# A change to a kernel

A Trainium2 kernel in Tile for eight cores. Each change is traced through the code before it is run; then its result is given, and at the end why.

## The inputs

From the reference program:

~~~python
kernel_name = 'mk_prb_d2_jaxref_r8_d37282'
~~~

The reference program's inputs, by name, type and shape, before any split over the cores:

~~~text
L0_attn_x: bfloat16 [2, 512, 256]
L0_attn_wq_idx: bfloat16 [256, 2048]
L0_attn_wk_idx: bfloat16 [256, 128]
L0_attn_w_iw: bfloat16 [256, 16]
L0_attn_wq: bfloat16 [256, 2048]
L0_attn_wk: bfloat16 [256, 128]
L0_attn_wv: bfloat16 [256, 128]
L0_attn_wo: bfloat16 [2048, 256]
L0_ffn_w_router: bfloat16 [256, 8]
L0_ffn_w_gate: bfloat16 [8, 256, 512]
L0_ffn_w_up: bfloat16 [8, 256, 512]
L0_ffn_w_down: bfloat16 [8, 512, 256]
L1_attn_A_log: bfloat16 [256, 16]
L1_attn_D_skip: bfloat16 [256]
L1_attn_W_x: bfloat16 [256, 96]
L1_attn_W_dt: bfloat16 [64, 256]
L1_attn_b_dt: bfloat16 [256]
L1_ffn_w_gate: bfloat16 [256, 1024]
L1_ffn_w_up: bfloat16 [256, 1024]
L1_ffn_w_down: bfloat16 [1024, 256]
~~~

## The kernel

This version passes the check below. Lines that stand in the diff are not repeated here, as marked.

~~~python
import numpy as np
import ml_dtypes
import concourse.bass as bass
import concourse.tile as tile
from concourse import mybir
F32 = mybir.dt.float32
BF = mybir.dt.bfloat16
H16 = mybir.dt.float16
ALU = mybir.AluOpType
ACTF = mybir.ActivationFunctionType
ALL = ("core_a", "core_b", "hbm")
GRP = [list(range(8))]
NEG = -1.0e30
def input_shard_spec():
    return {
        "L0_attn_x": ("core_a", None, None),
        "L0_ffn_w_gate": (ALL, None, None),
        "L0_ffn_w_up": (ALL, None, None),
        "L0_ffn_w_down": (ALL, None, None),
        "L1_attn_A_log": (("core_b", "hbm"), None),
        "L1_attn_W_dt": (None, ("core_b", "hbm")),
        "L1_attn_b_dt": (("core_b", "hbm"),),
    }
def _tables():
    p = np.arange(128)
    eye = np.eye(128, dtype=np.float32)
    cbf = np.concatenate([eye, NEG * eye], 1).astype(ml_dtypes.bfloat16)
    sumsel = (p[:, None] // 16 == np.arange(8)[None]).astype(np.float32)
    c16 = np.concatenate([eye, sumsel], 1).astype(np.float16)
    j, r, i = np.meshgrid(np.arange(4), np.arange(4), np.arange(32), indexing="ij")
    key = (128 * j + 4 * i + r).reshape(-1)
    mask = np.stack([(key[None] > (4 * p + rr)[:, None]) for rr in range(4)]).astype(ml_dtypes.bfloat16)
    ids = np.zeros((4, 128, 2, 2, 128), np.float16)
    for dg in range(4):
        for c in range(64):
            d = 64 * dg + c
            for th in range(2):
                ids[dg, d % 128, th, d // 128, 64 * th + c] = 1.0
    return cbf, c16, eye, mask, ids.reshape(4, 128, 512)
def kernel(tc, ins, outs):
    nc = tc.nc
    out = outs[0]
    v, s, g, t_, sy = nc.vector, nc.scalar, nc.gpsimd, nc.tensor, nc.sync
    cbf_d, c16_d, eye_d, mask_d, ids_d = [nc.inline_tensor(a, name=f"tab{i}") for i, a in enumerate(_tables())]
    from contextlib import ExitStack
    with ExitStack() as st:
# ... lines 47 to 82 stand in the diff
        mhalf = W.tile([128, 4], F32, name="mhalf")
        g.memset(mhalf[:], -0.5)
        def stats(src, mv):
            st6 = R.tile([128, 6], F32, name="st6", tag="st6")
            v.bn_stats(out=st6[:], in_=src)
            v.bn_aggr(out=mv, in_=st6[:])
        def rstd(var, n, nm):
            ve = R.tile([128, n], F32, name=nm + "e", tag=f"ve{n}")
            v.tensor_scalar(out=ve[:], in0=var, scalar1=1e-5, scalar2=None, op0=ALU.add)
            rs = R.tile([128, n], F32, name=nm + "r", tag=f"rs{n}")
            g.tensor_tensor(out=rs[:], in0=ve[:], in1=mhalf[:, 0:n], op=ALU.pow)
            return rs
        def norm(dst, src, mean, rs):
            v.tensor_scalar(out=dst, in0=src, scalar1=mean, scalar2=rs, op0=ALU.subtract, op1=ALU.mult)
        xo = A.tile([128, 256], BF, name="xo")
        v.tensor_copy(xo[:], xball[:, bass.ds(r_v, 1), :].squeeze(1))
        mv1 = A.tile([128, 2], F32, name="mv1")
        stats(xo[:], mv1[:])
        rs1 = rstd(mv1[:, 1:2], 1, "ln1")
        mvb = A.tile([128, 4, 2], F32, name="mvb")
        for r in range(4):
# ... lines 104 to 121 stand in the diff
            for r in range(4):
                t_.transpose(tq[:, r, :], xnb[:, r, k * 128:(k + 1) * 128], ident16)
            dst = xb[:, k, :].rearrange("p (j r i) -> p r j i", j=4, r=4)
            src = tq[:].rearrange("p r (j i) -> p r j i", j=4)
            if k == 0:
                s.copy(out=dst, in_=src)
            else:
                v.tensor_copy(dst, src)
        xall = A.tile([128, 8, 256], H16, name="xall")
        with tc.collective(replica_groups=GRP, shared_outs=[xall[:]], sems=1, stream="g1") as cc:
# ... lines 132 to 166 stand in the diff
        alog = W.tile([128, 8], BF, name="alog")
        dsk = W.tile([128, 2], BF, name="dsk")
# ... lines 169 to 176 stand in the diff
        iw = A.tile([128, 24], F32, name="iw")
        v.tensor_copy(iw[:], lg[:])
# ... lines 179 to 204 stand in the diff
            if h % 2 == 0:
# ... lines 206 to 214 stand in the diff
        cur = ips
        for q in range(4):
            v.max(out=m8[:, q, :], in_=cur[:])
            if q < 3:
                nxt = wk0 if q % 2 == 0 else wk1
                v.match_replace(out=nxt[:], in_to_replace=m8[:, q, :], in_values=cur[:], imm_value=-3.0e38)
                cur = nxt
# ... lines 222 to 283 stand in the diff
        ex = A.tile([128, 8], F32, name="ex")
        nmx = A.tile([128, 1], F32, name="nmx")
        v.tensor_scalar(out=nmx[:], in0=mx[:, 0:1], scalar1=-1.0, scalar2=None, op0=ALU.mult)
# ... lines 287 to 354 stand in the diff
        stats(x1[:], mv2[:])
        rs2 = rstd(mv2[:, 1:2], 1, "ln2")
        xn2 = A.tile([128, 256], H16, name="xn2")
        norm(xn2[:], x1[:], mv2[:, 0:1], rs2[:])
        tp = ps("tp2", (128, 2, 128), H16)
        for k in range(2):
            t_.transpose(tp[:, k, :], xn2[:, k * 128:(k + 1) * 128], ident16)
        xn2T = A.tile([128, 2, 128], H16, name="xn2T")
        s.copy(out=xn2T[:], in_=tp[:])
        xall2 = A.tile([128, 8, 256], H16, name="xall2")
        with tc.collective(replica_groups=GRP, shared_outs=[xall2[:]], sems=1, stream="g3") as cc:
            (sem,) = cc.sems
            inc = cc.remote_dma_broadcast_einops(xall2[:], xn2T[:].rearrange("p k t -> p (k t)"), remote_sem=sem, repeat="R p f -> S p R f")
# ... lines 368 to 378 stand in the diff
                        mm(o[:, j, :], wt[:, k, gh, j, :], xn2T[:, k, :], k == 0, k == 1)
# ... lines 380 to 386 stand in the diff
        zp = ps("zp", (128, 256))
        for th in range(2):
            for k in range(2):
                mm(zp[:].rearrange("p (t r) -> p t r", r=4), wz[:, th, k, :], xt(k, th), th + k == 0, th + k == 2)
        xs = ps("xs", (128, 256))
        for th in range(2):
            for k in range(2):
                mm(xs[:].rearrange("p (t r) -> p t r", r=4), ids[:, th, k, :], xt(k, th), th + k == 0, th + k == 2)
        az = A.tile([128, 256], F32, name="az")
# ... lines 396 to 445 stand in the diff
                mm(dr[:, th * 256:(th + 1) * 256], exd[:, 8 * th + i].rearrange("p d n -> p (d n)"), dt16[:], True, True)
            for th in range(2):
                mm(ur[:, th * 256:(th + 1) * 256], exd[:, 8 * th + i].rearrange("p d n -> p (d n)"), u16[:], True, True)
            dA = R.tile([128, 512], F32, name="dA", tag="dA")
            s.activation(dA[:], dr[:], ACTF.Exp, scale=negA[:, i:i + 1])
            dB = R.tile([128, 512], BF, name="dB", tag="dB")
            if i == 0:
                v.tensor_tensor(out=dB[:], in0=ur[:], in1=bc[:, 0, :], op=ALU.mult)
            else:
# ... lines 455 to 484 stand in the diff
~~~

## The check

Each version is built for the chip and then run in the instruction-level simulator with its race detector on. The run must end, and the outputs must be finite and agree with the reference within bounds. A version can fail by a data race, a semaphore race, a deadlock, NaN or inf, wrong values, a read of memory that it has not written, or a refusal by the build. The simulator fills memory that was never written with NaN and refuses most reads of bytes that still belong to an earlier tile. Tile gives a tile its slot at its first write; tiles of one tag take their slots in the order in which the code first writes them, while other ready work may be reordered; a deadlock over slots is found when the kernel is built. The race detector takes semaphore waits and drains, with what follows from them, as order. Queue order serves between TensorE's matmuls and transposes, except in the row-tile case below; on another engine it does not order a compute instruction's write after an earlier compute instruction's read, whatever the distance. It also counts as data races, when nothing orders them, two engines on one PSUM bank and 32-partition quadrant, reads included; two matmuls from different row tiles of one tiling mode into one bank and quadrant; and two Pool instructions in which different Q7 cores both read or both write the same 16 partitions, the cores being counted from each operand's start partition. A wait on an engine's compute instruction covers its earlier compute instructions. Most reads of SBUF or PSUM bytes last written under another tensor's name are refused, padding included.

## Change 1, to the kernel above

~~~diff
--- before.py
+++ after.py
@@ -47,36 +47,43 @@
         W = st.enter_context(tc.sbuf_pool(name="w", bufs=1))
         A = st.enter_context(tc.sbuf_pool(name="a", bufs=1))
         R = st.enter_context(tc.sbuf_pool(name="rot", bufs=4))
-        PS = st.enter_context(tc.psum_pool(name="ps", bufs=6))
+        PS = st.enter_context(tc.psum_pool(name="ps", bufs=4))
+        PM = st.enter_context(tc.psum_pool(name="pm", bufs=3))
         PA = st.enter_context(tc.psum_pool(name="pa", bufs=1))
+        st.enter_context(tc.manual_schedule())
         def ps(name, shape=(128, 512), dt=F32):
             return PS.tile(list(shape), dt, name=name, tag="mm")
+        def pm(name, shape=(128, 512), dt=F32):
+            return PM.tile(list(shape), dt, name=name, tag="mo")
         def mm(o, l, r, start, stop, **k):
             return t_.matmul(o, lhsT=l, rhs=r, start=start, stop=stop, **k)
-        r_v = v.snap(v.partition_id() % 4)
-        b4_t = t_.snap((t_.partition_id() // 4) * 4)
+        def kpn(nm):
+            return ins[nm][:, :].rearrange("(k p) n -> p k n", p=128)
         xball = W.tile([128, 4, 256], BF, name="xball")
         xsrc = ins["L0_attn_x"][0].rearrange("(p r) d -> p r d", r=4)
         sy.dma_start(out=xball[:, 0:2], in_=xsrc[:, 0:2])
         s.dma_start(out=xball[:, 2:4], in_=xsrc[:, 2:4])
+        r_v = v.snap(v.partition_id() % 4)
         eye32 = W.tile([128, 128], F32, name="eye32")
         s.dma_start(out=eye32[:], in_=eye_d[:, :])
         c16 = W.tile([128, 136], H16, name="c16")
         sy.dma_start(out=c16[:], in_=c16_d[:, :])
         wsm = W.tile([128, 2, 24], BF, name="wsm")
-        s.dma_start(out=wsm[:, :, 0:16], in_=ins["L0_attn_w_iw"][:, :].rearrange("(k p) n -> p k n", p=128))
-        s.dma_start(out=wsm[:, :, 16:24], in_=ins["L0_ffn_w_router"][:, :].rearrange("(k p) n -> p k n", p=128))
+        s.dma_start(out=wsm[:, :, 0:16], in_=kpn("L0_attn_w_iw"))
+        s.dma_start(out=wsm[:, :, 16:24], in_=kpn("L0_ffn_w_router"))
+        s.preload_act_table_set("silu_and_others")
         wqi = W.tile([128, 2, 2048], BF, name="wqi")
-        wqi_d = ins["L0_attn_wq_idx"][:, :].rearrange("(k p) n -> p k n", p=128)
+        wkk = W.tile([128, 2, 384], BF, name="wkk")
         for q in range(4):
-            sy.dma_start(out=wqi[:, :, q * 512:(q + 1) * 512], in_=wqi_d[:, :, q * 512:(q + 1) * 512])
-        wkk = W.tile([128, 2, 384], BF, name="wkk")
-        sy.dma_start(out=wkk[:, :, 0:128], in_=ins["L0_attn_wk_idx"][:, :].rearrange("(k p) n -> p k n", p=128))
+            sy.dma_start(out=wqi[:, :, q * 512:(q + 1) * 512], in_=kpn("L0_attn_wq_idx")[:, :, q * 512:(q + 1) * 512])
+            if q == 1:
+                sy.dma_start(out=wkk[:, :, 0:128], in_=kpn("L0_attn_wk_idx"))
+        cbf = W.tile([128, 256], BF, name="cbf")
+        sy.dma_start(out=cbf[:], in_=cbf_d[:, :])
         r_s = sy.partition_id() % 4
         c01 = W.tile([128, 512], BF, name="c01")
         sy.dma_start(out=c01[:], in_=mask_d[bass.ds(r_s, 1), :, :].squeeze(0))
-        cbf = W.tile([128, 256], BF, name="cbf")
-        sy.dma_start(out=cbf[:], in_=cbf_d[:, :])
+        b4_t = t_.snap((t_.partition_id() // 4) * 4)
         ident16 = c16[:, 0:128]
         identbf = cbf[:, 0:128]
         negid = cbf[:, 128:256]
@@ -104,18 +111,20 @@
             stats(xball[:, r, :], mvb[:, r, :])
         rsb = rstd(mvb[:, :, 1], 4, "lnb")
         xn32 = A.tile([128, 256], F32, name="xn32")
-        with tc.high_priority():
-            norm(xn32[:], xo[:], mv1[:, 0:1], rs1[:])
+        norm(xn32[:], xo[:], mv1[:, 0:1], rs1[:])
+        w32 = W.tile([128, 2, 24], F32, name="w32")
+        v.tensor_copy(w32[:], wsm[:])
         tp = ps("tp", (128, 2, 128))
         for k in range(2):
             t_.transpose(tp[:, k, :], xn32[:, k * 128:(k + 1) * 128], eye32[:])
         xnT = A.tile([128, 2, 128], H16, name="xnT")
         s.copy(out=xnT[:], in_=tp[:])
-        xnT32 = A.tile([128, 2, 128], F32, name="xnT32")
-        v.tensor_copy(xnT32[:], tp[:])
+        s.copy(out=wkk[0:1, 0, 128:129], in_=xnT[0:1, 0, 0:1])
         xnb = A.tile([128, 4, 256], H16, name="xnb")
         for r in range(4):
             norm(xnb[:, r, :], xball[:, r, :], mvb[:, r, 0:1], rsb[:, r:r + 1])
+        xnT32 = A.tile([128, 2, 128], F32, name="xnT32")
+        v.tensor_copy(xnT32[:], tp[:])
         xb = A.tile([128, 2, 512], H16, name="xb")
         for k in range(2):
             tq = ps("tq", (128, 4, 128), H16)
@@ -132,35 +141,24 @@
             (sem,) = cc.sems
             inc = cc.remote_dma_broadcast_einops(xall[:], xnT[:].rearrange("p k t -> p (k t)"), remote_sem=sem, repeat="R p f -> S p R f")
             cc.wait_inc(sem, inc, acquire=[xall[:]])
-        def later(t):
-            s.copy(out=t, in_=xnT[0:1, 0, 0:1])
         wq = W.tile([128, 2, 2048], BF, name="wq")
-        wq_d = ins["L0_attn_wq"][:, :].rearrange("(k p) n -> p k n", p=128)
-        later(wkk[0:1, 0, 128:129])
         for q, nm in ((1, "L0_attn_wk"), (2, "L0_attn_wv")):
-            sy.dma_start(out=wkk[:, :, q * 128:(q + 1) * 128], in_=ins[nm][:, :].rearrange("(k p) n -> p k n", p=128))
-        for q in range(2):
-            sy.dma_start(out=wq[:, :, q * 1024:(q + 1) * 1024], in_=wq_d[:, :, q * 1024:(q + 1) * 1024])
+            sy.dma_start(out=wkk[:, :, q * 128:(q + 1) * 128], in_=kpn(nm))
         wge = W.tile([128, 2, 512], BF, name="wge")
         sy.dma_start(out=wge[:], in_=ins["L0_ffn_w_gate"][0].rearrange("(k p) n -> p k n", p=128))
         wue = W.tile([128, 2, 512], BF, name="wue")
         sy.dma_start(out=wue[:], in_=ins["L0_ffn_w_up"][0].rearrange("(k p) n -> p k n", p=128))
+        for q in range(4):
+            sy.dma_start(out=wq[:, :, q * 512:(q + 1) * 512], in_=kpn("L0_attn_wq")[:, :, q * 512:(q + 1) * 512])
         wde = W.tile([128, 4, 256], BF, name="wde")
         sy.dma_start(out=wde[:], in_=ins["L0_ffn_w_down"][0].rearrange("(k p) n -> p k n", p=128))
         wo = W.tile([128, 16, 256], BF, name="wo")
-        sy.dma_start(out=wo[:], in_=ins["L0_attn_wo"][:, :].rearrange("(h p) n -> p h n", p=128))
+        for q in range(2):
+            sy.dma_start(out=wo[:, 8 * q:8 * q + 8, :], in_=ins["L0_attn_wo"][1024 * q:1024 * q + 1024, :].rearrange("(h p) n -> p h n", p=128))
         wx = W.tile([128, 2, 96], BF, name="wx")
-        sy.dma_start(out=wx[:], in_=ins["L1_attn_W_x"][:, :].rearrange("(k p) n -> p k n", p=128))
+        sy.dma_start(out=wx[:], in_=kpn("L1_attn_W_x"))
         wdt = W.tile([64, 64], BF, name="wdt")
         sy.dma_start(out=wdt[:], in_=ins["L1_attn_W_dt"][:, :])
-        wg2 = W.tile([128, 2, 1024], BF, name="wg2")
-        sy.dma_start(out=wg2[:], in_=ins["L1_ffn_w_gate"][:, :].rearrange("(k p) n -> p k n", p=128))
-        wu2 = W.tile([128, 2, 1024], BF, name="wu2")
-        sy.dma_start(out=wu2[:], in_=ins["L1_ffn_w_up"][:, :].rearrange("(k p) n -> p k n", p=128))
-        wd2 = W.tile([128, 2, 4, 256], BF, name="wd2")
-        sy.dma_start(out=wd2[:], in_=ins["L1_ffn_w_down"][:, :].rearrange("(h p j) n -> p h j n", p=128, j=4))
-        ids = W.tile([128, 2, 2, 128], H16, name="ids")
-        sy.dma_start(out=ids[:], in_=ids_d[bass.ds(r_s, 1), :, :].squeeze(0).rearrange("p (h k n) -> p h k n", h=2, k=2))
         bdt = W.tile([128, 1], BF, name="bdt")
         for q in range(2):
             sy.dma_start(out=bdt[q * 64:(q + 1) * 64, :], in_=ins["L1_attn_b_dt"][:].unsqueeze(1))
@@ -169,8 +167,32 @@
         with nc.allow_non_contiguous_dma(reason="tiny tables"):
             sy.dma_start(out=alog[:], in_=ins["L1_attn_A_log"][:, :].rearrange("(i d) n -> (d n) i", i=8))
             sy.dma_start(out=dsk[:], in_=ins["L1_attn_D_skip"][:].rearrange("(k p) -> p k", p=128))
-        w32 = W.tile([128, 2, 24], F32, name="w32")
-        v.tensor_copy(w32[:], wsm[:])
+        wg2 = W.tile([128, 2, 1024], BF, name="wg2")
+        sy.dma_start(out=wg2[:], in_=kpn("L1_ffn_w_gate"))
+        wu2 = W.tile([128, 2, 1024], BF, name="wu2")
+        sy.dma_start(out=wu2[:], in_=kpn("L1_ffn_w_up"))
+        ids = W.tile([128, 2, 2, 128], H16, name="ids")
+        sy.dma_start(out=ids[:], in_=ids_d[bass.ds(r_s, 1), :, :].squeeze(0).rearrange("p (h k n) -> p h k n", h=2, k=2))
+        wd2 = W.tile([128, 2, 4, 256], BF, name="wd2")
+        sy.dma_start(out=wd2[:], in_=ins["L1_ffn_w_down"][:, :].rearrange("(h p j) n -> p h j n", p=128, j=4))
+        def proj_mm(wt, q, nm):
+            o = ps(nm)
+            for hh in range(4):
+                h = 4 * q + hh
+                for k in range(2):
+                    mm(o[:, hh * 128:(hh + 1) * 128], wt[:, k, h * 128:(h + 1) * 128], xnT[:, k, :], k == 0, k == 1)
+            return o
+        def evac(eng, dst, src):
+            if eng == "s":
+                s.copy(out=dst, in_=src)
+            else:
+                v.tensor_copy(dst, src)
+        qiT = A.tile([128, 2048], H16, name="qiT")
+        kiT = A.tile([128, 512], H16, name="kiT")
+        def qi(q, eng):
+            o = proj_mm(wqi, q, "qi")
+            evac(eng, qiT[:, q * 512:(q + 1) * 512], o[:])
+        qi(0, "s")
         lg = PA.tile([128, 24], F32, name="lg", tag="pa0")
         for k in range(2):
             mm(lg[:], xnT32[:, k, :], w32[:, k, :], k == 0, k == 1)
@@ -179,26 +201,14 @@
         diag = A.tile([128, 16, 128], H16, name="diag")
         for h in range(16):
             g.tensor_scalar(out=diag[:, h, :], in0=ident16, scalar1=iw[:, h:h + 1], scalar2=1.0, op0=ALU.mult, op1=ALU.mult)
-        def proj(wt, dst, nm, engs):
-            for q in range(4):
-                o = ps(nm)
-                for hh in range(4):
-                    h = 4 * q + hh
-                    for k in range(2):
-                        mm(o[:, hh * 128:(hh + 1) * 128], wt[:, k, h * 128:(h + 1) * 128], xnT[:, k, :], k == 0, k == 1)
-                if engs[q] == "s":
-                    s.copy(out=dst[:, q * 512:(q + 1) * 512], in_=o[:])
-                else:
-                    v.tensor_copy(dst[:, q * 512:(q + 1) * 512], o[:])
-        qiT = A.tile([128, 2048], H16, name="qiT")
-        kiT = A.tile([128, 512], H16, name="kiT")
         o = ps("ki")
         for k in range(2):
             mm(o[:], wkk[:, k, 0:128], xb[:, k, :], k == 0, k == 1)
         s.copy(out=kiT[:], in_=o[:])
-        proj(wqi, qiT, "qi", "svsv")
+        qi(1, "v")
         ips = PA.tile([128, 512], F32, name="ips", tag="pa0")
-        for h in range(16):
+        rls = {}
+        def L(h):
             o = ps("L")
             mm(o[:], qiT[:, h * 128:(h + 1) * 128], kiT[:], True, True)
             rl = R.tile([128, 512], H16, name="rl", tag="rl")
@@ -206,9 +216,17 @@
                 s.activation(rl[:], o[:], ACTF.Relu)
             else:
                 v.tensor_scalar(out=rl[:], in0=o[:], scalar1=0.0, scalar2=None, op0=ALU.max)
-            mm(ips[:], diag[:, h, :], rl[:], h == 0, h == 15)
-            if h == 8:
-                mm(ips[:], negid, c01[:], False, False)
+            rls[h] = rl
+        L(0)
+        L(1)
+        qi(2, "s")
+        L(2)
+        qi(3, "v")
+        mm(ips[:], negid, c01[:], True, False)
+        for h in range(16):
+            mm(ips[:], diag[:, h, :], rls[h][:], False, h == 15)
+            if h + 3 < 16:
+                L(h + 3)
         m8 = A.tile([128, 4, 8], F32, name="m8")
         wk0 = A.tile([128, 512], F32, name="wk0")
         wk1 = A.tile([128, 512], F32, name="wk1")
@@ -222,62 +240,86 @@
         m01 = A.tile([128, 512], BF, name="m01")
         v.scalar_tensor_tensor(out=m01[:], in0=ips[:], scalar=m8[:, 3, 7:8], in1=c01[:], op0=ALU.is_ge, op1=ALU.is_gt)
         pT = A.tile([128, 4, 16, 128], BF, name="pT")
-        for j in range(1, 4):
-            g.memset(pT[:, j, :, 0:32 * j], 0.0)
         vaug = A.tile([128, 4, 129], BF, name="vaug")
         g.memset(vaug[:, :, 128:129], 1.0)
         kT = A.tile([128, 512], H16, name="kT")
+        qT = A.tile([128, 2048], H16, name="qT")
+        hT = A.tile([128, 4, 1024], BF, name="hT")
+        def unit(u, direct):
+            gg, ht = divmod(u, 4)
+            og = pm("eg")
+            ou = pm("eu")
+            for o, wt in ((og, wge), (ou, wue)):
+                for k in range(2):
+                    mm(o[:], wt[:, k, ht * 128:(ht + 1) * 128], xall[:, 4 * gg:4 * gg + 4, k * 128:(k + 1) * 128], k == 0, k == 1)
+            sg = R.tile([128, 512], BF, name="sg", tag="hh")
+            s.activation(sg[:], og[:], ACTF.Silu)
+            dst = hT[:, ht, gg * 512:(gg + 1) * 512]
+            if direct:
+                v.tensor_tensor(out=dst, in0=ou[:], in1=sg[:], op=ALU.mult)
+            else:
+                us = R.tile([128, 512], BF, name="eus", tag="us")
+                s.copy(out=us[:], in_=ou[:])
+                g.tensor_tensor(out=dst, in0=us[:], in1=sg[:], op=ALU.mult)
+        def qp(q, eng):
+            o = proj_mm(wq, q, "q")
+            evac(eng, qT[:, q * 512:(q + 1) * 512], o[:])
         o = ps("k")
         for k in range(2):
             mm(o[:], wkk[:, k, 128:256], xb[:, k, :], k == 0, k == 1)
         s.copy(out=kT[:], in_=o[:])
-        qT = A.tile([128, 2048], H16, name="qT")
-        proj(wq, qT, "q", "ssss")
+        for u in range(5):
+            unit(u, False)
+            if u < 4:
+                qp(u, "sssv"[u])
+        for j in range(1, 4):
+            g.memset(pT[:, j, :, 0:32 * j], 0.0)
         o = ps("v")
         for j in range(4):
             for k in range(2):
                 mm(o[:, j * 128:(j + 1) * 128], xb[:, k, j * 128:(j + 1) * 128], wkk[:, k, 256:384], k == 0, k == 1)
-        s.copy(out=vaug[:, :, 0:128], in_=o[:].rearrange("p (j d) -> p j d", j=4))
-        scale = float(128 ** -0.5)
-        HG = [4, 4, 8, 16]
-        qv = qT[:].rearrange("p (h t) -> p h t", h=16)
-        for j in range(4):
-            n = 128 - 32 * j
-            for h0 in range(0, 16, HG[j]):
-                nh = HG[j]
-                o = ps("S")
-                ov = o[:, 0:nh * n].rearrange("p (h t) -> p h t", h=nh)
-                mm(ov, kT[:, j * 128:(j + 1) * 128], qv[:, h0:h0 + nh, 32 * j:128], True, True)
-                s.activation(pT[:, j, h0:h0 + nh, 32 * j:128], ov, ACTF.Exp, scale=scale)
+        v.tensor_copy(vaug[:, :, 0:128], o[:].rearrange("p (j d) -> p j d", j=4))
         mt = ps("mt", (128, 4, 128), BF)
         for j in range(4):
             t_.transpose(mt[:, j, :], m01[:, j * 128:(j + 1) * 128], identbf)
         mT = A.tile([128, 4, 128], BF, name="mT")
         v.tensor_copy(mT[:], mt[:])
-        for h0 in (0, 8):
-            for j in range(4):
-                pv = pT[:, j, h0:h0 + 8, 32 * j:128]
-                eng = g if j == 3 else v
-                eng.tensor_tensor(out=pv, in0=pv, in1=mT[:, j, 32 * j:128].unsqueeze(1).broadcast_to([128, 8, 128 - 32 * j]), op=ALU.mult)
-        on = A.tile([128, 16, 128], BF, name="on")
-        rden = A.tile([128, 16], F32, name="rden")
-        oT = A.tile([128, 16, 128], BF, name="oT")
-        x1p = PA.tile([128, 256], F32, name="x1p", tag="pa1")
-        for h0 in range(0, 16, 3):
-            nh = min(3, 16 - h0)
-            o = ps("o", (128, 3, 129))
-            for hh in range(nh):
-                for j in range(4):
-                    mm(o[:, hh, :], pT[:, j, h0 + hh, :], vaug[:, j, :], j == 0, j == 3)
-            v.reciprocal(out=rden[:, h0:h0 + nh], in_=o[:, 0:nh, 128])
-            v.tensor_tensor(out=on[:, h0:h0 + nh, :], in0=o[:, 0:nh, 0:128], in1=rden[:, h0:h0 + nh].unsqueeze(2).broadcast_to([128, nh, 128]), op=ALU.mult)
-        for q in range(4):
-            o = ps("oT", (128, 4, 128), BF)
-            for hh in range(4):
-                t_.transpose(o[:, hh, :], on[:, 4 * q + hh, :], identbf)
-            s.copy(out=oT[:, 4 * q:4 * q + 4, :], in_=o[:])
-            for hh in range(4):
-                mm(x1p[:], oT[:, 4 * q + hh, :], wo[:, 4 * q + hh, :], q + hh == 0, False)
+        for u in range(5, 8):
+            unit(u, True)
+        s.preload_act_table_set("natural_log_exp_and_others")
+        scale = float(128 ** -0.5)
+        qv = qT[:].rearrange("p (h t) -> p h t", h=16)
+        ys = A.tile([128, 8, 256], BF, name="ys")
+        def S(j, h0, nh):
+            n = 128 - 32 * j
+            o = ps("S")
+            ov = o[:, 0:nh * n].rearrange("p (h t) -> p h t", h=nh)
+            mm(ov, kT[:, j * 128:(j + 1) * 128], qv[:, h0:h0 + nh, 32 * j:128], True, True)
+            s.activation(pT[:, j, h0:h0 + nh, 32 * j:128], ov, ACTF.Exp, scale=scale)
+        def keep(j, h0, nh, eng):
+            pv = pT[:, j, h0:h0 + nh, 32 * j:128]
+            eng.tensor_tensor(out=pv, in0=pv, in1=mT[:, j, 32 * j:128].unsqueeze(1).broadcast_to([128, nh, 128 - 32 * j]), op=ALU.mult)
+        def down(q, eng):
+            o = pm("ey", (128, 2, 256))
+            for hh in range(2):
+                Rr = 2 * q + hh
+                for ht in range(4):
+                    mm(o[:, hh, :], hT[:, ht, Rr * 128:(Rr + 1) * 128], wde[:, ht, :], ht == 0, ht == 3)
+            evac(eng, ys[:, 2 * q:2 * q + 2, :], o[:])
+        for hf_ in range(2):
+            b0 = 8 * hf_
+            S(0, b0, 4)
+            S(0, b0 + 4, 4)
+            keep(0, b0, 8, v)
+            down(2 * hf_, "v")
+            S(1, b0, 4)
+            S(1, b0 + 4, 4)
+            keep(1, b0, 8, v)
+            S(2, b0, 8)
+            keep(2, b0, 8, v)
+            down(2 * hf_ + 1, "v")
+            S(3, b0, 8)
+            keep(3, b0, 8, v)
         rt = iw[:, 16:24]
         mx = A.tile([128, 8], F32, name="mx")
         v.max(out=mx[:], in_=rt)
@@ -287,68 +329,83 @@
         s.activation(ex[:], rt, ACTF.Exp, bias=nmx[:])
         comb = A.tile([128, 8], F32, name="comb")
         csum = A.tile([128, 1], F32, name="csum")
-        v.scalar_tensor_tensor(out=comb[:], in0=rt, scalar=mx[:, 1:2], in1=ex[:], op0=ALU.is_ge, op1=ALU.mult)
-        v.tensor_reduce(out=csum[:], in_=comb[:], axis=mybir.AxisListType.X, op=ALU.add)
         crec = A.tile([128, 1], F32, name="crec")
-        v.reciprocal(out=crec[:], in_=csum[:])
-        v.tensor_scalar(out=comb[:], in0=comb[:], scalar1=crec[:], scalar2=None, op0=ALU.mult)
         dcomb = A.tile([128, 8, 128], BF, name="dcomb")
-        for e in range(8):
-            g.tensor_scalar(out=dcomb[:, e, :], in0=identbf, scalar1=comb[:, e:e + 1], scalar2=1.0, op0=ALU.mult, op1=ALU.mult)
-        hT = A.tile([128, 4, 1024], BF, name="hT")
-        ys = A.tile([128, 8, 256], BF, name="ys")
-        for gg in range(2):
-            for ht in range(4):
-                og = ps("eg")
-                ou = ps("eu")
-                for o, wt in ((og, wge), (ou, wue)):
-                    for k in range(2):
-                        mm(o[:], wt[:, k, ht * 128:(ht + 1) * 128], xall[:, 4 * gg:4 * gg + 4, k * 128:(k + 1) * 128], k == 0, k == 1)
-                sg = R.tile([128, 512], BF, name="sg", tag="hh")
-                s.activation(sg[:], og[:], ACTF.Silu)
-                v.tensor_tensor(out=hT[:, ht, gg * 512:(gg + 1) * 512], in0=ou[:], in1=sg[:], op=ALU.mult)
-            for q in range(2 * gg, 2 * gg + 2):
-                o = ps("ey", (128, 2, 256))
-                for hh in range(2):
-                    Rr = 2 * q + hh
-                    for ht in range(4):
-                        mm(o[:, hh, :], hT[:, ht, Rr * 128:(Rr + 1) * 128], wde[:, ht, :], ht == 0, ht == 3)
-                s.copy(out=ys[:, 2 * q:2 * q + 2, :], in_=o[:])
+        negA = A.tile([128, 8], F32, name="negA")
+        s.activation(negA[:], alog[:], ACTF.Exp)
         yr = A.tile([128, 8, 256], BF, name="yr")
         with tc.collective(replica_groups=GRP, shared_outs=[yr[:]], sems=1, stream="g2") as cc:
             (sem,) = cc.sems
             inc = cc.remote_dma_broadcast_einops(yr[:], ys[:], remote_sem=sem, rearrange="R p S f -> S p R f")
             cc.wait_inc(sem, inc, acquire=[yr[:]])
         exd = W.tile([128, 16, 8, 16], H16, name="exd")
+        wxr = W.tile([128, 2, 2, 8, 16], BF, name="wxr")
+        wxT = W.tile([64, 2, 128], BF, name="wxT")
+        wz = W.tile([128, 2, 2, 128], H16, name="wz")
+        bdt32 = A.tile([128, 1], F32, name="bdt32")
+        dmat = A.tile([128, 2, 256], H16, name="dmat")
+        dskf = A.tile([128, 2], F32, name="dskf")
         g.tensor_copy(exd[:], ident16.rearrange("p (i d) -> p i d", d=8).unsqueeze(3).broadcast_to([128, 16, 8, 16]))
-        wxr = W.tile([128, 2, 2, 8, 16], BF, name="wxr")
         for k in range(2):
             g.tensor_copy(wxr[:, k], wx[:, k, 64:96].rearrange("p (q n) -> p q n", q=2).unsqueeze(2).broadcast_to([128, 2, 8, 16]))
-        wxT = W.tile([64, 2, 128], BF, name="wxT")
-        o = ps("wxt", (64, 2, 128), BF)
+        o = pm("wxt", (64, 2, 128), BF)
         for k in range(2):
             t_.transpose(o[:, k, :], wx[:, k, 0:64], identbf)
         s.copy(out=wxT[:], in_=o[:])
-        wz = W.tile([128, 2, 2, 128], H16, name="wz")
         g.memset(wz[:], 0.0)
-        o = ps("wz", (128, 2, 64))
+        g.memset(dmat[:], 0.0)
+        o = pm("wz", (128, 2, 64))
         for k in range(2):
             mm(o[:, k, :], wxT[:, k, :], wdt[:], True, True)
         for th in range(2):
             s.copy(out=wz[:, th, :, 64 * th:64 * th + 64], in_=o[:])
-        negA = A.tile([128, 8], F32, name="negA")
-        s.activation(negA[:], alog[:], ACTF.Exp)
         v.tensor_scalar(out=negA[:], in0=negA[:], scalar1=-1.0, scalar2=None, op0=ALU.mult)
-        bdt32 = A.tile([128, 1], F32, name="bdt32")
         v.tensor_copy(bdt32[:], bdt[:])
-        dmat = A.tile([128, 2, 256], H16, name="dmat")
-        g.memset(dmat[:], 0.0)
-        dskf = A.tile([128, 2], F32, name="dskf")
         v.tensor_copy(dskf[:], dsk[:])
         for k in range(2):
             v.tensor_scalar(out=dmat[:, k, k * 128:(k + 1) * 128], in0=ident16, scalar1=dskf[:, k:k + 1], scalar2=None, op0=ALU.mult)
+        on = A.tile([128, 16, 128], BF, name="on")
+        rden = A.tile([128, 16], F32, name="rden")
+        oT = A.tile([128, 16, 128], BF, name="oT")
+        x1p = PA.tile([128, 256], F32, name="x1p", tag="pa0")
+        def PV(h0, nh):
+            o = ps("o", (128, 3, 129))
+            for hh in range(nh):
+                for j in range(4):
+                    mm(o[:, hh, :], pT[:, j, h0 + hh, :], vaug[:, j, :], j == 0, j == 3)
+            v.reciprocal(out=rden[:, h0:h0 + nh], in_=o[:, 0:nh, 128])
+            v.tensor_tensor(out=on[:, h0:h0 + nh, :], in0=o[:, 0:nh, 0:128], in1=rden[:, h0:h0 + nh].unsqueeze(2).broadcast_to([128, nh, 128]), op=ALU.mult)
+        def T(q):
+            o = pm("oT", (128, 4, 128), BF)
+            for hh in range(4):
+                t_.transpose(o[:, hh, :], on[:, 4 * q + hh, :], identbf)
+            s.copy(out=oT[:, 4 * q:4 * q + 4, :], in_=o[:])
+        def WO(q):
+            for hh in range(4):
+                mm(x1p[:], oT[:, 4 * q + hh, :], wo[:, 4 * q + hh, :], q + hh == 0, q + hh == 6)
+        PV(0, 3)
+        PV(3, 3)
+        PV(6, 2)
+        T(0)
+        PV(8, 3)
+        T(1)
+        WO(0)
+        PV(11, 3)
+        WO(1)
+        PV(14, 2)
+        v.scalar_tensor_tensor(out=comb[:], in0=rt, scalar=mx[:, 1:2], in1=ex[:], op0=ALU.is_ge, op1=ALU.mult)
+        v.tensor_reduce(out=csum[:], in_=comb[:], axis=mybir.AxisListType.X, op=ALU.add)
+        v.reciprocal(out=crec[:], in_=csum[:])
+        v.tensor_scalar(out=comb[:], in0=comb[:], scalar1=crec[:], scalar2=None, op0=ALU.mult)
         for e in range(8):
-            mm(x1p[:], dcomb[:, e, :], yr[:, e, :], False, e == 7)
+            v.tensor_scalar(out=dcomb[:, e, :], in0=identbf, scalar1=comb[:, e:e + 1], scalar2=None, op0=ALU.mult)
+        T(2)
+        T(3)
+        s.preload_act_table_set("silu_and_others")
+        WO(2)
+        for e in range(8):
+            mm(x1p[:], dcomb[:, e, :], yr[:, e, :], False, False)
+        WO(3)
         x1 = A.tile([128, 256], F32, name="x1")
         v.tensor_tensor(out=x1[:], in0=x1p[:], in1=xo[:], op=ALU.add)
         mv2 = A.tile([128, 2], F32, name="mv2")
@@ -368,11 +425,11 @@
             cc.wait_inc(sem, inc, acquire=[xall2[:]])
         wg2v = wg2[:].rearrange("p k (h q j) -> p k h j q", h=2, j=4)
         wu2v = wu2[:].rearrange("p k (h q j) -> p k h j q", h=2, j=4)
-        hf = A.tile([128, 2, 4, 128], F32, name="hf")
-        ha = A.tile([128, 2, 4, 128], F32, name="ha")
+        hf = A.tile([128, 2, 4, 128], H16, name="hf")
+        ha = A.tile([128, 2, 4, 128], H16, name="ha")
         for gh in range(2):
-            og = ps("fg", (128, 4, 128))
-            ou = ps("fu", (128, 4, 128))
+            og = pm("fg", (128, 4, 128))
+            ou = pm("fu", (128, 4, 128))
             for o, wt in ((og, wg2v), (ou, wu2v)):
                 for j in range(4):
                     for k in range(2):
@@ -380,7 +437,12 @@
             sg = R.tile([128, 4, 128], F32, name="sg2", tag="dA")
             s.activation(sg[:], og[:], ACTF.Silu)
             v.tensor_tensor(out=hf[:, gh], in0=ou[:], in1=sg[:], op=ALU.mult)
+        s.preload_act_table_set("natural_log_exp_and_others")
+        for gh in range(2):
             s.activation(ha[:, gh], hf[:, gh], ACTF.Abs)
+        M = A.tile([128, 2, 2, 128], H16, name="M")
+        N = A.tile([128, 2, 2, 128], H16, name="N")
+        hs = A.tile([128, 2, 4, 128], BF, name="hs")
         def xt(k, th=None):
             lo, hi = (0, 128) if th is None else (64 * th, 64 * th + 64)
             return xall2[:, bass.ds(b4_t, 4), k * 128 + lo:k * 128 + hi].rearrange("p r t -> p t r")
@@ -396,50 +458,31 @@
         s.activation(az[:], zp[:], ACTF.Abs, bias=bdt32[:])
         s.activation(az[:], az[:], ACTF.Exp, scale=-1.0)
         s.activation(az[:], az[:], ACTF.Ln, bias=1.0)
+        bc = A.tile([128, 2, 512], BF, name="bc")
+        bo = []
+        for q in range(2):
+            o = pm("bcr")
+            for k in range(2):
+                mm(o[:].rearrange("p (t r) -> p t r", r=4), wxr[:, k, q].rearrange("p d n -> p (d n)"), xt(k), k == 0, k == 1)
+            bo.append(o)
+        s.copy(out=bc[:, 0, :], in_=bo[0][:])
+        for gh in range(2):
+            v.tensor_tensor(out=M[:, gh], in0=ha[:, gh, 0:2, :], in1=ha[:, gh, 2:4, :], op=ALU.max)
+            v.tensor_tensor(out=N[:, gh], in0=ha[:, gh, 0:2, :], in1=ha[:, gh, 2:4, :], op=ALU.min)
         z = A.tile([128, 256], F32, name="z")
         v.tensor_scalar(out=z[:], in0=zp[:], scalar1=bdt32[:], scalar2=0.0, op0=ALU.add, op1=ALU.max)
         dt16 = A.tile([128, 256], H16, name="dt16")
         v.tensor_tensor(out=dt16[:], in0=z[:], in1=az[:], op=ALU.add)
         u16 = A.tile([128, 256], H16, name="u16")
         v.tensor_tensor(out=u16[:], in0=xs[:], in1=dt16[:], op=ALU.mult)
-        bc = A.tile([128, 2, 512], BF, name="bc")
-        for q in range(2):
-            o = ps("bcr")
-            for k in range(2):
-                mm(o[:].rearrange("p (t r) -> p t r", r=4), wxr[:, k, q].rearrange("p d n -> p (d n)"), xt(k), k == 0, k == 1)
-            s.copy(out=bc[:, q, :], in_=o[:])
-        def ffn_tail():
-            M = A.tile([128, 2, 2, 128], F32, name="M")
-            N = A.tile([128, 2, 2, 128], F32, name="N")
-            for gh in range(2):
-                v.tensor_tensor(out=M[:, gh], in0=ha[:, gh, 0:2, :], in1=ha[:, gh, 2:4, :], op=ALU.max)
-                v.tensor_tensor(out=N[:, gh], in0=ha[:, gh, 0:2, :], in1=ha[:, gh, 2:4, :], op=ALU.min)
-            v.tensor_tensor(out=M[:, :, 0, :], in0=M[:, :, 0, :], in1=M[:, :, 1, :], op=ALU.min)
-            v.tensor_tensor(out=N[:, :, 0, :], in0=N[:, :, 0, :], in1=N[:, :, 1, :], op=ALU.max)
-            v.tensor_tensor(out=M[:, :, 0, :], in0=M[:, :, 0, :], in1=N[:, :, 0, :], op=ALU.max)
-            hs = A.tile([128, 2, 4, 128], BF, name="hs")
-            for gh in range(2):
-                v.tensor_tensor(out=ha[:, gh], in0=ha[:, gh], in1=M[:, gh, 0, :].unsqueeze(1).broadcast_to([128, 4, 128]), op=ALU.is_ge)
-                g.tensor_tensor(out=hs[:, gh], in0=hf[:, gh], in1=ha[:, gh], op=ALU.mult)
-            fps = PA.tile([128, 256], F32, name="fps", tag="pa1")
-            for k in range(2):
-                mm(fps[:], xn2T[:, k, :], dmat[:, k, :], k == 0, False)
-            for gh in range(2):
-                for j in range(4):
-                    mm(fps[:], hs[:, gh, j, :], wd2[:, gh, j, :], False, gh == 1 and j == 3)
-            fo = A.tile([128, 256], BF, name="fo")
-            v.tensor_tensor(out=fo[:], in0=fps[:], in1=x1[:], op=ALU.add)
-            fall = A.tile([128, 8, 256], BF, name="fall")
-            with tc.collective(replica_groups=GRP, shared_outs=[fall[:]], sems=1, stream="g4") as cc:
-                (sem,) = cc.sems
-                inc = cc.remote_dma_broadcast_einops(fall[:], fo[:], remote_sem=sem, repeat="R p f -> S p R f")
-                cc.wait_inc(sem, inc, acquire=[fall[:]])
-            return fall
-        fall = ffn_tail()
         yp = PA.tile([128, 2, 4, 32], F32, name="yp", tag="pa0")
         fin = A.tile([128, 2, 4, 256], BF, name="fin")
-        first = True
-        for i in range(8):
+        fo = A.tile([128, 256], BF, name="fo")
+        fall = A.tile([128, 8, 256], BF, name="fall")
+        yos = [A.tile([128, 128], BF, name=f"yo{a}") for a in range(2)]
+        yalls = [A.tile([128, 8, 128], BF, name=f"yall{a}") for a in range(2)]
+        tiles = {}
+        def rep(i):
             dr = ps("dr")
             ur = ps("ur")
             for th in range(2):
@@ -455,30 +498,74 @@
                 us = R.tile([128, 512], BF, name="us", tag="us")
                 s.copy(out=us[:], in_=ur[:])
                 g.tensor_tensor(out=dB[:], in0=us[:], in1=bc[:, 0, :], op=ALU.mult)
+            tiles[i] = (dA, dB)
+        def scan(i):
+            dA, dB = tiles[i]
             hh = R.tile([128, 512], BF, name="hh", tag="hh")
             v.tensor_tensor_scan(out=hh[:], data0=dA[:], data1=dB[:], initial=0.0, op0=ALU.mult, op1=ALU.add)
+            return hh
+        def ysum(i, hh):
             hc = R.tile([128, 512], BF, name="hc", tag="hc")
             v.tensor_tensor(out=hc[:], in0=hh[:], in1=bc[:, 1, :], op=ALU.mult)
             hv = hc[:].rearrange("p (t r) -> p r t", r=4)
             a, ii = divmod(i, 4)
             for r in range(4):
-                mm(yp[:, a, r, 8 * ii:8 * ii + 8], hv[:, r, :], c16[:, 128:136], first, True, skip_group_check=True)
-                first = False
-            if ii == 3:
-                yo = A.tile([128, 128], BF, name=f"yo{a}")
-                s.copy(out=yo[:], in_=yp[:, a].rearrange("p r d -> p (r d)"))
-                yall = A.tile([128, 8, 128], BF, name=f"yall{a}")
-                with tc.collective(replica_groups=GRP, shared_outs=[yall[:]], sems=1, stream=f"g5{a}") as cc:
-                    (sem,) = cc.sems
-                    inc = cc.remote_dma_broadcast_einops(yall[:], yo[:], remote_sem=sem, repeat="R p f -> S p R f")
-                    cc.wait_inc(sem, inc, acquire=[yall[:]])
-                for b in range(2):
-                    for r in range(4):
-                        (g if a == 0 else v).tensor_tensor(
-                            out=fin[:, b, r, :].rearrange("p (g d) -> p g d", g=4)[:, :, 32 * a:32 * a + 32],
-                            in0=fall[:, 4 * b + r, :].rearrange("p (g d) -> p g d", g=4)[:, :, 32 * a:32 * a + 32],
-                            in1=yall[:, 4 * b:4 * b + 4, r * 32:(r + 1) * 32],
-                            op=ALU.add,
-                        )
-        for b in range(2):
-            sy.dma_start(out=out[b].rearrange("(p r) d -> p r d", r=4), in_=fin[:, b])
+                mm(yp[:, a, r, 8 * ii:8 * ii + 8], hv[:, r, :], c16[:, 128:136], i + r == 0, True, skip_group_check=True)
+        def send(a):
+            s.copy(out=yos[a][:], in_=yp[:, a].rearrange("p r d -> p (r d)"))
+            with tc.collective(replica_groups=GRP, shared_outs=[yalls[a][:]], sems=1, stream=f"g5{a}") as cc:
+                (sem,) = cc.sems
+                inc = cc.remote_dma_broadcast_einops(yalls[a][:], yos[a][:], remote_sem=sem, repeat="R p f -> S p R f")
+                cc.wait_inc(sem, inc, acquire=[yalls[a][:]])
+        def final(a):
+            for b in range(2):
+                v.tensor_tensor(
+                    out=fin[:, b].rearrange("p r (g d) -> p r g d", g=4)[:, :, :, 32 * a:32 * a + 32],
+                    in0=fall[:, 4 * b:4 * b + 4, :].rearrange("p r (g d) -> p r g d", g=4)[:, :, :, 32 * a:32 * a + 32],
+                    in1=yalls[a][:, 4 * b:4 * b + 4, :].rearrange("p g (r d) -> p r g d", r=4),
+                    op=ALU.add,
+                )
+                if a == 1:
+                    (sy if b == 0 else s).dma_start(out=out[b].rearrange("(p r) d -> p r d", r=4), in_=fin[:, b])
+        fps = pm("fps", (128, 256))
+        def ffn1():
+            v.tensor_tensor(out=M[:, :, 0, :], in0=M[:, :, 0, :], in1=M[:, :, 1, :], op=ALU.min)
+            v.tensor_tensor(out=N[:, :, 0, :], in0=N[:, :, 0, :], in1=N[:, :, 1, :], op=ALU.max)
+            v.tensor_tensor(out=M[:, :, 0, :], in0=M[:, :, 0, :], in1=N[:, :, 0, :], op=ALU.max)
+            for gh in range(2):
+                v.tensor_tensor(out=ha[:, gh], in0=ha[:, gh], in1=M[:, gh, 0, :].unsqueeze(1).broadcast_to([128, 4, 128]), op=ALU.is_ge)
+                v.tensor_tensor(out=hs[:, gh], in0=hf[:, gh], in1=ha[:, gh], op=ALU.mult)
+            for k in range(2):
+                mm(fps[:], xn2T[:, k, :], dmat[:, k, :], k == 0, False)
+            for gh in range(2):
+                for j in range(4):
+                    mm(fps[:], hs[:, gh, j, :], wd2[:, gh, j, :], False, gh == 1 and j == 3)
+        def ffn2():
+            v.tensor_tensor(out=fo[:], in0=fps[:], in1=x1[:], op=ALU.add)
+            with tc.collective(replica_groups=GRP, shared_outs=[fall[:]], sems=1, stream="g4") as cc:
+                (sem,) = cc.sems
+                inc = cc.remote_dma_broadcast_einops(fall[:], fo[:], remote_sem=sem, repeat="R p f -> S p R f")
+                cc.wait_inc(sem, inc, acquire=[fall[:]])
+        rep(0)
+        s.copy(out=bc[:, 1, :], in_=bo[1][:])
+        rep(1)
+        h0 = scan(0)
+        rep(2)
+        ysum(0, h0)
+        h1 = scan(1)
+        ffn1()
+        rep(3)
+        ysum(1, h1)
+        for i in range(2, 8):
+            hi = scan(i)
+            if i + 2 < 8:
+                rep(i + 2)
+            if i == 3:
+                ffn2()
+            ysum(i, hi)
+            if i == 5:
+                send(0)
+            if i == 7:
+                send(1)
+        final(0)
+        final(1)
~~~

### Trace

1. Hunks in order.
 - Pools: `PS` goes from 6 to 4 slots, a new `PM` has 3 (tag "mo"), `PA` stays at 1; `manual_schedule` is entered; the first loads are reordered and an ACT table preload is added.
 - Norm: `high_priority` goes, `w32` moves up, the `xnT32` copy moves after `xnb`.
 - Loads: `wq`, `wo`, `wg2`, `wd2`, `ids` are reordered or split.
 - Projection and index loop: `qi(q)` is interleaved with `L(h)`; `ips` now starts with the mask matmul.
 - Expert FFN becomes `unit`/`down`, interleaved with attention.
 - Output projection: `PV`, `T`, `WO`; `x1p` moves to tag "pa0".
 - Tail: `hf`, `ha`, `M`, `N` become fp16; `rep`/`scan`/`ysum` are pipelined; `fps` moves to "mo"; `final` uses one wider add per batch.

2. PSUM space. The old printed tags were 6 "mm" + "pa0" + "pa1" = 8 banks. The new ones are 4 "mm" + 3 "mo" + 1 "pa0" = 8, since `x1p` takes "pa0" and `fps` takes "mo". The Trainium skill gives 8 banks of 2 KiB, and the largest tile is 512 fp32, exactly one bank. It fits.

3. SBUF. `hf` and `ha` fall from 4 KiB to 2 KiB each per partition, and `M` and `N` from 2 KiB to 1 KiB. No sizeable new tile appears. The total shrinks.

4. Does the single "pa0" slot form a cycle? First writes run `lg`, `ips`, `x1p`, `yp`. `lg` is last read by the `iw` copy, which stands before the first `ips` matmul. `ips` is last read by the `m01` instruction, before `WO(0)`. `x1p` is last read by the `x1` add, before `ysum(0)`. Each release precedes the next first write in program order.

5. Index loop, tag "rl" with 4 slots. L(0), L(1), L(2) fill three. At h=0 the matmul reads rl0, then L(3) takes the fourth. At h=1, rl1 is read and L(4) needs rl0's slot, already read. At h=12, L(15) takes rl11's slot, whose reader was issued one trip earlier. h=13..15 allocate nothing. The "mm" tiles of `L` and `qi` are each evacuated by an instruction that follows directly. `qi(2)` covers heads 8..11 and `qi(3)` 12..15, both before L(8).

6. `ips` flags: `mm(ips[:], negid, c01[:], True, False)` clears the bank once, all heads pass False, and h=15 stops. Only one start occurs, so no partial sum is lost. The mask is added once, as before.

7. `unit` on 3 "mo" slots. Unit 0 takes eg0 and eu0; unit 1 takes the third for eg1 and eg0's for eu1, freed by Silu on ACT. Every reader of an old tile stands earlier in the code than the new first write, so in-order queues cannot form a circle. For u<5 the Pool multiply reads `us[:]` and `sg[:]`, both SBUF, so Pool never touches PSUM. For u=5..7 VectorE reads one PSUM tensor, `ou`, and one SBUF tensor. "hh" and "us" hold 512 bf16 in both of their uses.

8. `down(q)` needs `hT` columns of gg = q//2: all eight units are issued before the first `down`. q=0..3 writes ys 0..7, and the g2 collective follows. Complete.

9. Attention coverage. For b0 in 0, 8: S(0) has 4+4 heads at n=128 (512 columns), S(1) 4+4 at 96 (384), S(2) 8 at 64 (512), S(3) 8 at 32 (256). All 16 heads are written. The columns below 32j come from `g.memset(pT[:, j, :, 0:32 * j], 0.0)`, before any PV. `mT` is copied before `keep`. No unwritten byte is read.

10. PV/T order. T(0) needs heads 0..3, given by PV(0,3) and PV(3,3); T(1) needs up to 7, given by PV(6,2); T(2) and T(3) follow PV(14,2). PV(6,2) and PV(14,2) fill two of three rows, and the reads use `0:nh`. Closed.

11. `x1p` flags: start is `q + hh == 0`, met only at (0,0); stop is `q + hh == 6`, met only at (3,3), the last matmul since `WO(3)` follows the `dcomb` matmuls. One clear, in a bank no other open group uses. `dcomb` is written by VectorE after `comb` is normalised, before use.

12. Table sets. Does a Silu run under the exp set? The second `silu_and_others` preload stands after all of attention's Exp and before the g3 FFN; the exp/ln preload precedes Abs, Exp and Ln. The Trainium skill says the compiler back end puts a load before activations that need one, and that abs is in every set. Whether that pass respects the preload call is not printed, but nothing needs an absent function here.

13. fp16 top-2. M0, M1 are pair maxima and N0, N1 pair minima; max(min(M0,M1), max(N0,N1)) is the second largest of four. `ha` is the exact absolute value of the rounded `hf`, so the `is_ge` compare is consistent. Could rounding create ties? A tie of second and third keeps one extra hidden value for a few groups of four; that is a small addition to a sum over 512 kept terms. A residual risk on values, not a certain one.

14. `zp`, `xs`, `bcr`. The "mo" order is fg, fu, fg, fu, bcr, bcr, fps. `bo[1]` stays live until the copy after `rep(0)`; `fps` is first written in `ffn1`, after that copy. `bc[:, 0]` is written before rep(0) reads it, `bc[:, 1]` before `ysum(0)`.

15. Scan pipeline. "mm" tiles: zp, xs, then dr0, ur0, dr1, ur1; rep(2) reuses older ones. ur0 is read by VectorE in rep(0), later ones by ACT. "dA": sg2 twice, dA0, dA1, then dA2 on the first sg2 slot, read long before. At i=2, scan(2) precedes rep(4), which takes dA0's slot, read by scan(0). At i=5, rep(7) takes scan(3)'s slot. No slot waits on later code.

16. `yp`: `i + r == 0` starts once, the rest overwrite their own columns, whose bits it cleared. `send(0)` reads yp[:,0] on ACT in the bank where ysum(6) will write; the skill calls concurrent bank access a collision, but both are accesses of one Tile tensor, which Tile serialises. `tp`, read by ACT and VectorE, and `zp`, read by both, close alike.

17. Collectives g4, g50, g51 each have their own stream, semaphore and bufs=1 tile, and their order is the same on all cores; `fo`, `yos[a]` are written before sending. If the wait blocks an in-order queue, its send needs only earlier instructions. No cross-core circle.

18. `final`: out is [128,4,4,32], `fall` gives p r g 32, and `yalls` "p g (r d) -> p r g d" gives the same shape. Three free dims match the skill's three 3-D patterns for this layout, all in SBUF. a=0 and a=1 cover all 64 columns of each group before the stores. Correct.

19. Moved loads: the `wo` halves give h = 8q..8q+7; `wkk[0:1, 0, 128:129]` is written by ACT, then overwritten by the wk load, a tracked dependency, with every reader after it. `w32` follows the `wsm` loads.

20. Weighing: nothing met ends in a failure. The riskiest new access is `fps` and the second `bcr` sharing three "mo" slots, closed by `s.copy(out=bc[:, 1, :], in_=bo[1][:])` standing before `ffn1()`. What remains is fp16 ties and the unseen behaviour of `manual_schedule` with collectives. The forecast is that the version passes.

Verdict before the run: it passes the check (chance of passing: 79 in 100).

### Result

The version passed the check.

## Why change 1 passed

A near version deadlocked:

~~~text
concourse.bass_interp.DeadlockException: Deadlock detected!
Tile fps_946 (needed by I-999, InstMatmult from kernel.py::59) is waiting for a slot of tag 'pa0' of pool 'pa' (bufs=1); all of that tag's slots are held by yp_938.
If the tiles on a line above must be live at the same time, raise bufs= for their tag or give some of them another tag.
Core 0, ins I-1000, InstMatmult from kernel.py::59 deadlocked waiting for instruction I-999, InstMatmult from kernel.py::59 to start in instruction I-1000
Core 0, ins I-1001, InstMatmult from kernel.py::59 deadlocked waiting for instruction I-1000, InstMatmult from kernel.py::59 to start in instruction I-1001
[cut]
~~~

From that version to this one:

~~~diff
--- before.py
+++ after.py
@@ -383,5 +383,5 @@
         def WO(q):
             for hh in range(4):
-                mm(x1p[:], oT[:, 4 * q + hh, :], wo[:, 4 * q + hh, :], q + hh == 0, False)
+                mm(x1p[:], oT[:, 4 * q + hh, :], wo[:, 4 * q + hh, :], q + hh == 0, q + hh == 6)
         PV(0, 3)
         PV(3, 3)
@@ -528,5 +528,5 @@
                 if a == 1:
                     (sy if b == 0 else s).dma_start(out=out[b].rearrange("(p r) d -> p r d", r=4), in_=fin[:, b])
-        fps = PA.tile([128, 256], F32, name="fps", tag="pa0")
+        fps = pm("fps", (128, 256))
         def ffn1():
             v.tensor_tensor(out=M[:, :, 0, :], in0=M[:, :, 0, :], in1=M[:, :, 1, :], op=ALU.min)
~~~

The weakest place is the bank for `fps`. The change drops tag "pa1" and chains `lg`, `ips`, `x1p` and `yp` through "pa0" with bufs=1. `ysum(0)` writes `yp` before `ffn1()` first writes `fps`, and `yp` stays in use until `send(1)` reads `yp[:, a]`. `fps = pm("fps", (128, 256))` puts it on the three "mo" slots. By its turn the earlier readers of that tag (the `hf` multiplies and the copies of `bo`) stand earlier in the code and wait on nothing later.

In the near version `fps` stood under "pa0". Its message says `fps_946` waits for a slot "held by yp_938". I-999 is likely the first `fps` matmul in `ffn1()`. The matmuls of `ysum(1)` to `ysum(7)` come after it in TensorE's order, which `manual_schedule` fixes, and only they lead to the release of `yp`, so the wait closes a cycle. The rule comes from the message: two tiles live together need two slots of their tag, or different tags. Banks still total 4 + 3 + 1 = 8. The other differing line, the stop flag in `WO`, is on `x1p`, which held that slot before `yp` and had already given it up; it changes no slot. The deadlock gives no program, so nothing of it reaches a chip.

The trace in hindsight. The forecast was right. Step 4 with step 2 carried it: "pa0" runs `lg`, `ips`, `x1p`, `yp`, each released before the next, and `fps` goes to "mo". The trace never asked what `fps` in "pa0" would have done against the long-lived `yp`.

Step 20 is false: "closed by `s.copy(out=bc[:, 1, :], in_=bo[1][:])`". In step 14's order fg, fu, fg, fu, bcr, bcr, fps, the seventh tile on three slots follows the fourth, the second `fu`, freed by the `hf` multiply; with any free slot, `bo[0]` was copied earlier too. The `bo[1]` copy is not needed for the slot.

The result settles step 13's tie doubt for these inputs.

To carry over. When a change merges PSUM tags under a fixed schedule, list each tag's first writes and last reads in code order, and check that no tile of a one-slot tag is first written while an earlier holder of that same tag still has writes or reads queued behind it on the same engine.
